# A change to a kernel

A Trainium2 kernel in raw Bass. Each change is traced through the code before it is run; then its result is given, and at the end why.

## The inputs

From the reference program:

~~~python
kernel_name = 'mk_early_fusion_d1_tok_img512_r4_4e34ba'
~~~

The reference program's inputs, by name, type and shape:

~~~text
x: float32 [8, 518, 518, 3]
txt: float32 [8, 77, 128]
L0_tok_conv_w: float32 [16, 16, 15, 128]
L0_tok_conv_b: float32 [128]
L0_tok_gamma: float32 [128]
L0_tok_beta: float32 [128]
L0_tok_dense_w: float32 [128, 128]
L0_tok_dense_b: float32 [128]
L0_attn_W_in: float32 [128, 1536]
L0_attn_b_in: float32 [1536]
L0_attn_W_out: float32 [512, 128]
L0_attn_b_out: float32 [128]
L0_ffn_pos_w: float32 [128, 1, 3]
L0_ffn_pos_b: float32 [128]
L0_ffn_qkv_w: float32 [384, 128]
L0_ffn_qkv_b: float32 [384]
L0_ffn_wo_w: float32 [128, 128]
L0_ffn_wo_b: float32 [128]
~~~

## The kernel

This version passes the check below. Parts that the changes do not touch are left out, as marked.

~~~python
from contextlib import ExitStack
import concourse.bass as bass
from concourse import mybir
B, IMG, CH = 8, 518, 3
P, D = 16, 128
G = (IMG - P) // P + 1
TXT = 77
L = G * G + TXT
NT = (L + 127) // 128
NPT = G * G // 128
LP = NT * 128
LAST = L - (NT - 1) * 128
U = P + 2
UV = U * CH
KU = 2 * UV
NK = U // 2
HA, DK = 8, 64
NP = HA // 2
HF, DF = 8, 16
TOK_EPS, EPS = 1e-3, 1e-5
NEG = -3.0e38
MASK = -1.0e9
SHIFTS = [(1, 1), (1, 0), (1, 2), (0, 1), (2, 1)]
Q_PARTS = [0, 0, 1, 1, 0, 2, 1, 2]
K_PARTS = [0, 1, 0, 1, 2, 0, 2, 1]
def tok_order():
    names = []
    for s in range(NPT + 1):
        if s < NPT:
            names.append(("XT", s))
        if s > 0:
            names.append(("Y", s - 1))
    return names + [("ZT", 0), ("H", 0)]
FILLS = (tok_order() + ["X1T"] + [("OT", i) for i in range(NT // 3)] + ["RES"] + ["X2T", "FQ", "FK", "FV"])
PER_CYCLE = [(len(FILLS) + 1) // 2, len(FILLS) // 2]
def fill(name, c):
    n = FILLS.index(name)
    return n % 2, c * PER_CYCLE[n % 2] + n // 2
STEPS = 2 * NT
TILES = {2 + (NT - 1) * hh + max(i - 1, 0): [] for hh in range(2) for i in range(NT)}
# ... lines 41 to 43 left out
NB = len(TILES)
HALF = 512
MAIN = 2 * HALF
TAIL = L - MAIN
def blocks(step):
    return [(t, k, HALF * j + 128 * k) for j, t in enumerate(TILES[step]) for k in range(t % NT + 1)]
def fours(items):
    return [items[g:g + 4] for g in range(0, len(items), 4)]
WG = fours(range(NT))
def step_events(n, sparse, causal, carried_sparse, carried_causal):
    w = [("turn_sparse", n - 2, j) for j in range(len(WG))]
    sw = [("sum_sparse", n - 2, j) for j in range(len(WG))]
    if not (sparse if n >= 2 else carried_sparse):
        w = sw = [None] * len(WG)
    c, sc = [], []
    if (causal and n - 1 in TILES) or (carried_causal and n == 0):
        count = len(fours(blocks((n - 1) % STEPS)))
        c = [("turn_causal", n - 1, j) for j in range(count)]
        sc = [("sum_causal", n - 1, j) for j in range(count)]
    c += [None] * (3 - len(c))
    sc += [None] * (3 - len(sc))
    ev = [("logits", n, 0) if sparse else None, w[0], w[1],
          ("proj_q", 0, 0) if causal and n == 0 else None,
          ("proj_v", 0, 0) if causal and n == 1 else None,
          ("scores", n, 0) if causal and n in TILES else None,
          sw[0], w[2], ("exp_all", n, 0) if sparse else None, sw[1], c[0], sw[2],
          c[1], sc[0], c[2], sc[1], sc[2],
          ("proj_k", 0, 0) if causal and n == 0 else None,
          ("proj_last", 0, 0) if causal and n == 1 else None,
          ("exp_causal", n, 0) if causal and n in TILES else None]
    return [e for e in ev if e]
def count_groups(event, n):
    if event == "scores":
        return int(TILES[n][0] % NT == NT - 1)
    return {"turn_causal": 1, "turn_sparse": 1, "proj_last": 2}.get(event, 0)
def number_groups(start, steps, *kind):
    at = {}
    for n in range(steps):
        for event in step_events(n, *kind):
            at[event] = start
            start += count_groups(*event[:2])
    return at, start
def round_groups(sparse, causal):
    return (number_groups(0, STEPS, sparse, causal, False, False)[1],
            number_groups(0, STEPS, sparse, causal, sparse, causal)[1])
def groups_before(c, p):
    own = round_groups(c != 0 if isinstance(c, int) else True, c != B if isinstance(c, int) else True)[1]
    full, alone = round_groups(True, True)[1], round_groups(False, True)[1]
    assert full % 2 == 0 and alone % 2 == 0 and own % 2 == 0
    before = 0 if isinstance(c, int) and c == 0 else (c - 1) * (NP * full) + NP * alone
    return before if isinstance(p, int) and p == 0 else before + (p - 1) * own
def plan(c, p, sparse, causal, carried):
    first = round_groups(sparse, causal)[0]
    kind = (sparse, causal, sparse and carried, causal and carried)
    steps = STEPS
    if isinstance(p, int) and p == NP:
        kind, steps = (False, False, sparse, causal), 2
    at, _end = number_groups(first if carried else 0, steps, *kind)
    return steps, kind, at, groups_before(c, p)
def build(nc, x, txt, conv_w, conv_b, gamma, beta, dense_w, dense_b, W_in, b_in, W_out, b_out,
          pos_w, pos_b, qkv_w, qkv_b, wo_w, wo_b, out):
    f32, bf16 = mybir.dt.float32, mybir.dt.bfloat16
    ALU = mybir.AluOpType
    ACT = mybir.ActivationFunctionType
    AX = mybir.AxisListType
    ctx = ExitStack()
    with ctx:
        def sb(name, shape, dt=f32):
            return ctx.enter_context(nc.sbuf_tensor(name, shape, dt))
        def sem(name):
            return ctx.enter_context(nc.semaphore(name))
        ident = sb("ident", [128, 128])
# ... lines 116 to 129 left out
        WT = sb("WT", [D, 4, D])
        X = sb("X", [128, NPT, U * UV])
        Wp = sb("Wp", [D, 3, 2, DK])
        O = sb("O", [128, NT, HA, DK])
        stack = sb("stack", [128, 2, HF, LP], bf16)
        qk = sb("qk", [128, 3, LP])
        H = sb("H", [128, NT, D])
        X1 = sb("X1", [128, NT, D])
        H1 = sb("H1", [128, NT, D])
        OUTB = sb("OUTB", [128, NT, D])
        xT = sb("xT", [128, LP])
        xpT = sb("xpT", [128, LP])
        Vf = sb("Vf", [128, NT, HF, DF + 1])
        A = sb("A", [128, 3, L])
        E1 = sb("E1", [128, 2, LP])
        PB = sb("PB", [128, LP])
        tail = sb("tail", [128, TAIL])
        PT = sb("PT", [128, 2, NT * 128])
        st = sb("st", [128, NT, 6])
        mv = sb("mv", [128, NT, 2])
        rstd = sb("rstd", [128, NT])
        vareps = sb("vareps", [128, NT])
        newton = sb("newton", [128, NT])
        negmax = sb("negmax", [128, 2, 2])
        negparts = sb("negparts", [128, 2])
        rowsum = sb("rowsum", [128, 2, 2])
        rinv = sb("rinv", [128, 2])
# ... lines 157 to 163 left out
        XT = PT
        columns = E1[:, :, :].rearrange("p a t -> p (a t)")[:, 0:6 * 128].rearrange("p (s n) -> p s n", s=6)
        Vp = qk[:, 2, :].rearrange("p (t d) -> p t d", t=NT)
        Oflat = O[:, :, :, :].rearrange("p t h d -> p (t h d)")
        parts = Oflat[:, 0:3 * LP].bitcast(bf16).rearrange("p (a s t) -> p a s t", a=2, s=3)
        qkf = qk[:, 0:2, :]
        Oc = X1
        OcT = xT
        logit_ps = ctx.enter_context(nc.psum_tensor("logit_ps", [128, 3 * HALF], f32))
        causal_ps = ctx.enter_context(nc.psum_tensor("causal_ps", [128, 4 * HALF], f32))
        out_ps = ctx.enter_context(nc.psum_tensor("out_ps", [128, HALF], f32))
        ring = [logit_ps, causal_ps]
        score_ps = causal_ps[:, 0:MAIN]
        turn_ps = [causal_ps[:, MAIN + HALF * i:MAIN + HALF * i + HALF] for i in (0, 1)]
        causal_sums = out_ps[:, 0:2 * DK]
        sparse_sums = out_ps[:, 2 * DK:2 * DK + NT * (DF + 1)].rearrange("p (t e) -> p t e", t=NT)
        scratch = nc.dram_tensor("qk_parts", (2, 3, D, LP), bf16, kind="Internal").ap()
        w_loaded = sem("w_loaded")
        fold_loaded = sem("fold_loaded")
        zeroed = sem("zeroed")
        consts = sem("consts")
        setup_v = sem("setup_v")
        setup_g = sem("setup_g")
        setup_pe = sem("setup_pe")
        setup_done = sem("setup_done")
        x_loaded = [sem(f"x_loaded{i}") for i in range(NPT)]
        x_ready = sem("x_ready")
        ring_done = [sem("ring_done0"), sem("ring_done1")]
        ring_free = [sem("ring_free0"), sem("ring_free1")]
# ... lines 193 to 210 left out
        pos_v = sem("pos_v")
        split_v = sem("split_v")
        parts_stored = sem("parts_stored")
        stacked = sem("stacked")
        logit_done = sem("logit_done")
        logit_free = sem("logit_free")
        top8 = sem("top8")
        cut8 = sem("cut8")
        top16 = sem("top16")
        cut16 = sem("cut16")
        marked = sem("marked")
        chosen = sem("chosen")
        weighed = sem("weighed")
        head_free = sem("head_free")
        frecip = sem("frecip")
        out2_done = sem("out2_done")
        out2_free = sem("out2_free")
        stored = sem("stored")
        held_v = sem("held_v")
        held_g = sem("held_g")
        held_pe = sem("held_pe")
        held_a = sem("held_a")
        def wait_copied(eng, name, c):
            buf, n = fill(name, c)
            eng.wait_ge(ring_free[buf], n + 2)
        def score_number(c, p, n):
            return c * (NP * (3 + NB)) + (p * (3 + NB) + n)
        def causal_step(c, p, step):
            return c * (NP * NB) + (p * NB + (step - 2 if step >= 0 else step))
        def step_scores(c, p, step):
            return c * (NP * (3 + NB)) + (p * (3 + NB) + (step + 1 if step >= 0 else step))
        def sparse_tile(c, p, n):
            return (c - 1) * (HF * NT) + (p * STEPS + n)
        def sums_read(m):
            return m - 2 if m - 2 in TILES or m < 2 else -1
        def hold(eng, s, value, counter):
            eng.wait_ge(s, value)
            eng.sem_inc(counter, 1)
        conv_v = conv_w.rearrange("h w c d -> w c h d")
        FIRST_LOADS, ALL_LOADS = 17, 19
# ... lines 251 to 253 left out
        def _(sp):
            def load(dst, src):
                sp.dma_start(dst, src).then_inc(w_loaded, 16)
# ... lines 257 to 282 left out
            win_v = W_in.rearrange("c (p h s d) -> p s c h d", p=NP, h=2, s=3)
            def patches(b, row, rows, j0=0, e0=0, e1=UV):
                start = x_flat[b].offset + (row * IMG * CH + j0 * P * CH - CH + e0)
                return bass.AP(x.tensor, start, [[P * CH, G - j0], [IMG * CH, rows], [1, e1 - e0]])
# ... lines 287 to 300 left out
            def store(b):
                sp.wait_ge(out2_free, b * 2 + 3)
                sp.dma_start(out[b, 0:NPT * 128, :].rearrange("(t p) d -> p t d", p=128),
                             OUTB[:, 0:NPT, :]).then_inc(stored, 16)
                sp.dma_start(out[b, NPT * 128:L, :], OUTB[0:LAST, NT - 1, :]).then_inc(stored, 16)
            def cycle(c, first, last):
                sp.wait_ge(h_free, c + 1)
# ... lines 308 to 319 left out
                sp.wait_ge(parts_stored, c * 32 + 32)
                for a, which in enumerate((Q_PARTS, K_PARTS)):
                    for r, s in enumerate(which):
                        sp.dma_start(stack[DF * r:DF * r + DF, a, :, :],
                                     scratch[a, s].rearrange("(h d) t -> d h t", h=HF)).then_inc(stacked, 16)
            load_images(0, first=True)
            cycle(0, True, False)
            with sp.Fori(1, B - 1) as c:
                cycle(c, False, False)
            cycle(B - 1, False, True)
            store(B - 1)
            sp.wait_ge(stored, B * 32 + 16)
        @block.gpsimd
        def _(pool):
            nc.gpsimd.memset(stage[:, 0:5 * NK * D], 0.0).then_inc(zeroed, 1)
            nc.gpsimd.memset(ident[:, :], 0.0).then_inc(held_g, 1)
            nc.gpsimd.memset(mask_b[:, :], 0.0).then_inc(held_g, 1)
            nc.gpsimd.memset(X[0:32, 0, 0:UV], 0.0).then_inc(held_g, 1)
            nc.gpsimd.memset(H[:, NT - 1, :], 0.0).then_inc(h_free, 1)
            nc.gpsimd.memset(xpT[:, L:LP], 0.0).then_inc(held_g, 1)
            nc.gpsimd.memset(Vf[:, :, :, DF:DF + 1], 1.0).then_inc(held_g, 1)
            pool.wait_ge(held_g, 5)
            nc.gpsimd.affine_select(out=ident[:, :], in_=ident[:, :], compare_op=ALU.not_equal, fill=1.0,
                                    base=0, pattern=[[-1, 128]], channel_multiplier=1).then_inc(consts, 1)
            nc.gpsimd.affine_select(out=mask_b[:, :], in_=mask_b[:, :], compare_op=ALU.is_ge, fill=MASK,
                                    base=0, pattern=[[-1, 128]], channel_multiplier=1).then_inc(consts, 1)
            pool.wait_ge(consts, 2)
            nc.gpsimd.tensor_copy(ident_b[:, :], ident[:, :]).then_inc(consts, 1)
            pool.wait_ge(fold_loaded, 16 * 30)
            nc.gpsimd.tensor_tensor(Wf[0:KU], fold[0:KU, 0], fold[0:KU, 1], ALU.add).then_inc(setup_g, 1)
            for s in range(2, 5):
                pool.wait_ge(setup_g, s - 1)
                nc.gpsimd.tensor_tensor(Wf[0:KU], Wf[0:KU], fold[0:KU, s], ALU.add).then_inc(setup_g, 1)
            pool.sem_inc(chosen, 2)
            def halos(c):
                if not (isinstance(c, int) and c == 0):
                    hold(pool, chosen, (c - 1) * (HF * NT) + 2, held_g)
                for i in range(NPT):
                    each = 96 if i == 0 else 64
                    hold(pool, x_loaded[i], c * each + each, held_g)
                    for r in range(4):
                        halo = X[32 * r:32 * r + 1, i, :].rearrange("p (u e) -> p u e", u=U)[:, 0:U, 0:CH]
                        last = nc.gpsimd.memset(halo, 0.0)
                    last.then_inc(x_ready, 1)
            def weights(c):
                with pool.Fori(0, HF * NT // 6) as g:
                    for k in range(6):
                        hold(pool, cut16, (c - 1) * (HF * NT) + (g * 6 + (k + 1)), held_g)
                        nc.gpsimd.tensor_scalar(A[:, k % 3, :], A[:, k % 3, :], NEG, None, ALU.is_equal
                                                ).then_inc(marked, 1)
                        pool.wait_ge(logit_free, (c - 1) * (HF * NT) + (g * 6 + (k + 2)))
                        hold(pool, marked, (c - 1) * (HF * NT) + (g * 6 + (k + 1)), held_g)
                        nc.gpsimd.tensor_tensor(A[:, k % 3, :], A[:, k % 3, :], E1[:, k % 2, 0:L], ALU.mult
                                                ).then_inc(chosen, 1)
            halos(0)
            with pool.Fori(1, B) as c:
                halos(c)
                weights(c)
            weights(B)
        def fill_wait(pe, name, c):
            buf, n = fill(name, c)
            pe.wait_ge(ring_free[buf], n + 1)
            return ring[buf], ring_done[buf]
        def chunks(start, width):
            cuts = [start] + [x for x in range(HALF, 3 * HALF, HALF) if start < x < start + width] + [start + width]
            return list(zip(cuts, cuts[1:]))
        @block.tensor
        def _(pe):
            def transposes(dst, src_of, n, rows=128):
                for t in range(n):
                    last = nc.tensor.transpose(dst[0:rows, 128 * t:128 * t + 128], src_of(t), ident[:, :])
                return last
            pe.wait_ge(consts, 3)
            pe.wait_ge(setup_v, 3)
            nc.tensor.matmul(ring[1][:, 0:D], columns[:, 0, :], dW[:, :], start=True, stop=True)
            for q in range(NP):
                last = nc.tensor.matmul(ring[1][:, HALF:HALF + D], columns[:, 1 + q, :], Wo1[:, q, :],
                                        start=(q == 0), stop=(q == NP - 1))
            last.then_inc(setup_pe, 1)
            pe.wait_ge(w_loaded, 16 * ALL_LOADS)
            for s in range(4):
                last = nc.tensor.transpose(ring[0][:, D * s:D * s + D], rawT[:, s, :], ident[:, :])
            last.then_inc(setup_pe, 1)
            pe.wait_ge(setup_done, 3)
            nc.tensor.matmul(out_ps[:, 0:D], columns[:, 5, :], WT[:, 3, :], start=True, stop=True
                             ).then_inc(setup_pe, 1)
            pe.wait_ge(setup_done, 4)
            pe.wait_ge(setup_g, 4)
            for free in (*ring_free, wp_free, score_free, sum_free, logit_free, head_free, out2_free):
                pe.sem_inc(free, 1)
            pe.sem_inc(turn_free, 2)
            def tokens(c):
                for name in tok_order():
                    kind, i = name
                    acc, done = fill_wait(pe, name, c)
                    if kind == "XT":
                        pe.wait_ge(x_ready, c * NPT + (i + 1))
                        transposes(acc, lambda t: X[:, i, KU * t:KU * t + KU], NK, KU).then_inc(done, 1)
                    elif kind == "Y":
                        wait_copied(pe, ("XT", i), c)
                        for t in range(NK):
                            last = nc.tensor.matmul(acc[:, 0:D], XT[0:KU, i % 2, 128 * t:128 * t + 128],
                                                    Wf[0:KU, t, :], start=(t == 0), stop=(t == NK - 1))
                        last.then_inc(done, 1)
                    elif kind == "ZT":
                        pe.wait_ge(z_ready, c + 1)
                        transposes(acc, lambda t: X1[:, t, :], NPT).then_inc(done, 1)
                    else:
                        wait_copied(pe, ("ZT", 0), c)
                        for t in range(NPT):
                            last = nc.tensor.matmul(acc[:, 128 * t:128 * t + 128], xT[:, 128 * t:128 * t + 128],
                                                    gW[:, :], start=True, stop=True)
                        last.then_inc(done, 1)
                acc, done = fill_wait(pe, "X1T", c)
                pe.wait_ge(x1_ready, c + 1)
                transposes(acc, lambda t: X1[:, t, :], NT).then_inc(done, 1)
                wait_copied(pe, "X1T", c)
                pe.sem_inc(held_pe, 1)
            def turn(base, n, srcs, ptlen=None):
                pe.wait_ge(turn_free, base + (n + 1))
                bank = turn_ps[n % 2]
                for j, src in enumerate(srcs):
                    w = src.shape[-1]
                    last = nc.tensor.transpose(bank[0:w, 128 * j:128 * j + 128], src, ident[:, :])
                last.then_inc(turn_done, 1)
            def copied(base, n):
                pe.wait_ge(turn_free, base + (n + 3))
            def a_round(c, p, sparse, causal, carried):
                steps, kind, at, base = plan(c, p, sparse, causal, carried)
                for m in range(steps):
                    for key in step_events(m, *kind):
                        tensor_event(c, p, m, key, sparse, causal, at, base)
            def tensor_event(c, p, m, key, sparse, causal, at, base):
                    event, n, j = key
                    if event == "logits":
                        pe.wait_ge(logit_free, sparse_tile(c, p, n) + 1)
                        h, i = 2 * p + n // NT, n % NT
                        for c0, c1 in chunks(0, L):
# ... lines 458 to 488 left out
                    elif event == "scores":
# ... lines 490 to 493 left out
                        for j, t in enumerate(TILES[n]):
# ... lines 495 to 497 left out
                            if i == NT - 1:
                                g = at[key]
                                pe.wait_ge(turn_free, base + (g + 1))
                                bank = turn_ps[g % 2]
                                nc.tensor.matmul(bank[:, 0:TAIL], q, qk[rows, 1, MAIN:L], start=True, stop=False)
                                nc.tensor.matmul(bank[:, 0:TAIL], ident_b[:, :], mask_b[:, 0:TAIL],
                                                 start=False, stop=True).then_inc(turn_done, 1)
                            width = min(128 * (i + 1), MAIN)
                            for c0, c1 in chunks(HALF * j, width):
                                diagonal = i < NT - 1 and c1 == HALF * j + width
                                last = nc.tensor.matmul(score_ps[:, c0:c1], q,
                                                        qk[rows, 1, c0 - HALF * j:c1 - HALF * j],
                                                        start=True, stop=not diagonal)
                                if order == 0 and j == 0:
                                    last.then_inc(wp_free, 1)
                            if i < NT - 1:
                                d0 = HALF * j + 128 * i
                                last = nc.tensor.matmul(score_ps[:, d0:d0 + 128], ident_b[:, :], mask_b[:, :],
                                                        start=False, stop=True)
                        last.then_inc(score_done, 1)
                    elif event == "turn_sparse":
                        if j == 0:
                            pe.wait_ge(chosen, sparse_tile(c, p, n) + 3)
                        turn(base, at[key], [A[:, n % 3, 128 * k:min(128 * k + 128, L)] for k in WG[j]])
                    elif event == "sum_sparse":
                        i, h = n % NT, 2 * p + n // NT
                        if j == 0 and causal:
                            pe.wait_ge(sum_free, causal_step(c, p, sums_read(m)) + 2)
                        if j == 0 and i == 0:
                            pe.wait_ge(head_free, (c - 1) * HF + (2 * p + (n // NT + 1)))
                        copied(base, at["turn_sparse", n, j])
                        for k in WG[j]:
                            rows = LAST if k == NT - 1 else 128
                            last = nc.tensor.matmul(sparse_sums[:, i, :], PT[0:rows, 0, 128 * k:128 * k + 128],
                                                    Vf[0:rows, k, h, :], start=(k == 0), stop=(k == NT - 1))
                        if j == len(WG) - 1:
                            last.then_inc(weighed, 1)
                    elif event == "turn_causal":
                        if j == 0:
                            pe.wait_ge(score_free, step_scores(c, p, n) + 2)
                        turn(base, at[key], [PB[:, o:o + (LAST if k == NT - 1 else 128)]
                                             for _t, k, o in fours(blocks(n % STEPS))[j]])
                    elif event == "sum_causal":
                        if j == 0:
                            pe.wait_ge(sum_free, causal_step(c, p, n) + 1)
                        copied(base, at["turn_causal", n, j])
                        groups = fours(blocks(n % STEPS))
                        for q, (t, k, _o) in enumerate(groups[j]):
                            hh, i = divmod(t, NT)
                            o = DK * TILES[n % STEPS].index(t)
                            rows = LAST if k == NT - 1 else 128
                            last = nc.tensor.matmul(causal_sums[:, o:o + DK],
                                                    PT[0:rows, 1, 512 * j + 128 * q:512 * j + 128 * q + 128],
                                                    Vp[0:rows, k, DK * hh:DK * hh + DK],
                                                    start=(k == 0), stop=(k == i))
                        if j == len(groups) - 1:
                            last.then_inc(sum_done, 1)
            def output(c):
                pe.wait_ge(head_free, (c - 1) * HF + (HF + 1))
                transposes(ring[0], lambda t: Oc[:, t, :], NT).then_inc(out2_done, 1)
                pe.wait_ge(out2_free, (c - 1) * 2 + 2)
                for t in range(NT):
                    last = nc.tensor.matmul(ring[1][:, 128 * t:128 * t + 128], OcT[:, 128 * t:128 * t + 128],
                                            WT[:, 3, :], start=True, stop=True)
                last.then_inc(out2_done, 1)
            def projections(c, first):
# ... lines 564 to 583 left out
                for s, name in enumerate(("FQ", "FK")):
# ... lines 585 to 587 left out
                    last.then_inc(done, 1)
                acc, done = fill_wait(pe, "FV", c)
                for t in range(NT):
                    last = nc.tensor.matmul(acc[:, 128 * t:128 * t + 128], xpT[:, 128 * t:128 * t + 128],
                                            WT[:, 2, :], start=True, stop=True)
                last.then_inc(done, 1)
            def sparse_inputs(c):
                pe.wait_ge(stacked, (c - 1) * 256 + 256)
                wait_copied(pe, "FV", c - 1)
            tokens(0)
            a_round(0, 0, False, True, False)
# ... lines 599 to 618 left out
        def _(act):
            def taken(name, c):
                buf, n = fill(name, c)
                act.wait_ge(ring_done[buf], n + 1)
                return ring[buf], ring_free[buf]
            def seed(c, k, n):
                act.wait_ge(ln_v, c * 21 + (7 * k + 3))
                nc.scalar.activation(rstd[:, 0:n], vareps[:, 0:n], ACT.Ln).then_inc(seeded, 1)
                act.wait_ge(seeded, c * 6 + (2 * k + 1))
                nc.scalar.activation(rstd[:, 0:n], rstd[:, 0:n], ACT.Exp, scale=-0.5).then_inc(seeded, 1)
            def tokens(c):
                for i in range(NPT):
                    acc, free = taken(("XT", i), c)
                    nc.scalar.copy(XT[0:KU, i % 2, 0:128 * NK], acc[0:KU, 0:128 * NK]).then_inc(free, 1)
                seed(c, 0, NPT)
                acc, free = taken(("ZT", 0), c)
                nc.scalar.copy(xT[:, 0:128 * NPT], acc[:, 0:128 * NPT]).then_inc(free, 1)
                seed(c, 1, NT)
                acc, free = taken("X1T", c)
                nc.scalar.copy(xT[:, :], acc[:, 0:LP]).then_inc(free, 1)
            def copy_turned(bank, slot, q0, tiles):
                short = tiles[-1] == NT - 1
                full = len(tiles) - short
                if full:
                    last = nc.scalar.copy(PT[:, slot, 128 * q0:128 * (q0 + full)], bank[:, 0:128 * full])
                if short:
                    o = 128 * (q0 + full)
                    last = nc.scalar.copy(PT[0:LAST, slot, o:o + 128], bank[0:LAST, 128 * full:128 * full + 128])
                last.then_inc(turn_free, 1)
            def a_round(c, p, sparse, causal, carried):
                steps, kind, at, base = plan(c, p, sparse, causal, carried)
                def turned(g):
                    act.wait_ge(turn_done, base + (g + 1))
                    return turn_ps[g % 2]
                def projected(s):
                    hold(act, score_done, score_number(c, p, s) + 1, held_a)
                for key in [e for m in range(steps) for e in step_events(m, *kind)]:
                    event, n, j = key
                    if event == "turn_sparse":
                        copy_turned(turned(at[key]), 0, 4 * j, WG[j])
                    elif event == "turn_causal":
                        copy_turned(turned(at[key]), 1, 4 * j, [k for _t, k, _o in fours(blocks(n % STEPS))[j]])
                    elif event == "proj_q":
                        projected(0)
                        nc.scalar.activation(qk[:, 0, 0:MAIN], score_ps, ACT.Identity, bias=bqkv[:, p, 0:1],
                                             scale=DK ** -0.5).then_inc(score_free, 1)
                    elif event == "proj_v":
                        projected(2)
                        nc.scalar.copy(qk[:, 2, 0:MAIN], score_ps).then_inc(score_free, 1)
                    elif event == "proj_k":
                        projected(1)
                        nc.scalar.activation(qk[:, 1, 0:MAIN], score_ps, ACT.Identity, bias=bqkv[:, p, 1:2],
                                             scale=1.0).then_inc(score_free, 1)
                    elif event == "proj_last":
                        bank = turned(at[key])
                        act.sem_inc(held_a, 1)
                        nc.scalar.activation(qk[:, 0, MAIN:LP], bank[:, 0:128], ACT.Identity,
                                             bias=bqkv[:, p, 0:1], scale=DK ** -0.5)
                        nc.scalar.activation(qk[:, 1, MAIN:LP], bank[:, 128:256], ACT.Identity,
                                             bias=bqkv[:, p, 1:2], scale=1.0).then_inc(turn_free, 1)
                        nc.scalar.copy(qk[:, 2, MAIN:LP], turned(at[key] + 1)[:, 0:128]).then_inc(turn_free, 1)
                    elif event == "scores" and count_groups(event, n):
                        nc.scalar.copy(tail[:, :], turned(at[key])[:, 0:TAIL]).then_inc(turn_free, 1)
                    elif event == "exp_all":
                        act.wait_ge(chosen, sparse_tile(c, p, n) + 1)
                        act.wait_ge(cut8, sparse_tile(c, p, n) + 1)
                        nc.scalar.activation(E1[:, n % 2, 0:L], logit_ps[:, 0:L], ACT.Exp,
                                             bias=negtop[:, n % 3:n % 3 + 1], scale=1.0).then_inc(logit_free, 1)
                    elif event == "exp_causal":
                        act.wait_ge(rowmax, causal_step(c, p, n) + 1)
                        s = n % 2
                        if TILES[n][0] % NT == NT - 1:
# ... lines 691 to 698 left out
            def output(c):
                act.wait_ge(out2_done, (c - 1) * 2 + 1)
                nc.scalar.copy(OcT[:, :], ring[0][:, 0:LP]).then_inc(out2_free, 1)
            def projections(c):
                for f in range(NT // 3):
                    acc, free = taken(("OT", f), c)
                    nc.scalar.copy(OTs[:, 1536 * f:1536 * f + 1536], acc[:, 0:1536]).then_inc(free, 1)
                seed(c, 2, NT)
                acc, free = taken("X2T", c)
                nc.scalar.copy(xT[:, :], acc[:, 0:LP]).then_inc(free, 1)
                for s, name in enumerate(("FQ", "FK")):
                    acc, free = taken(name, c)
# ... lines 711 to 738 left out
        def _(dve):
            def taken(name, c):
                buf, n = fill(name, c)
                dve.wait_ge(ring_done[buf], n + 1)
                return ring[buf], ring_free[buf]
            def bcast(row, n):
                return row.unsqueeze(1).broadcast_to((128, n, row.shape[-1]))
# ... lines 746 to 750 left out
            nc.vector.tensor_copy(columns[:, 5, :], fqkv[:, 2:3].broadcast_to((128, 128))).then_inc(setup_v, 1)
            nc.vector.tensor_scalar(gW[:, :], dW[:, :], cols[:, 0:1], None, ALU.mult).then_inc(setup_v, 1)
            nc.vector.tensor_scalar(bqkv[:, :, 0], bqkv[:, :, 0], DK ** -0.5, None, ALU.mult).then_inc(setup_v, 1)
            nc.vector.tensor_scalar(fqkv[:, 0:1], fqkv[:, 0:1], D ** -0.5, None, ALU.mult).then_inc(setup_v, 1)
            nc.vector.tensor_scalar(posw1[:, :], cols[:, 3:4], 1.0, None, ALU.add).then_inc(setup_v, 1)
            dve.wait_ge(setup_pe, 1)
            nc.vector.tensor_tensor(dbB[:, :], ring[1][:, 0:D], dbB[:, :], ALU.add).then_inc(setup_done, 1)
# ... lines 758 to 762 left out
            dve.wait_ge(setup_pe, 3)
            nc.vector.tensor_tensor(woB[:, :], out_ps[:, 0:D], woB[:, :], ALU.add).then_inc(setup_done, 1)
            def layernorm(src, dst, n, eps, c, k, ready):
                base = 7 * k
# ... lines 767 to 773 left out
                dve.wait_ge(ln_v, c * 21 + (base + 2))
                nc.vector.tensor_scalar(vareps[:, 0:n], mv[:, 0:n, 1], eps, None, ALU.add).then_inc(ln_v, 1)
                dve.wait_ge(seeded, c * 6 + (2 * k + 2))
                y, v, w = rstd[:, 0:n], vareps[:, 0:n], newton[:, 0:n]
# ... lines 778 to 789 left out
            def tokens(c):
                for i in range(NPT):
                    acc, free = taken(("Y", i), c)
                    nc.vector.tensor_tensor(H[:, i, :], acc[:, 0:D], convB[:, :], ALU.add).then_inc(free, 1)
                wait_copied(dve, ("Y", NPT - 2), c)
                wait_copied(dve, ("Y", NPT - 1), c)
                layernorm(H, X1, NPT, TOK_EPS, c, 0, z_ready)
                acc, free = taken(("H", 0), c)
                nc.vector.tensor_tensor(H[:, 0:NPT, :], acc[:, 0:NPT * D].rearrange("p (t d) -> p t d", t=NPT),
                                        bcast(dbB[:, :], NPT), ALU.add).then_inc(free, 1)
                dve.wait_ge(txt_loaded, c * 16 + 16)
                wait_copied(dve, ("H", 0), c)
                layernorm(H, X1, NT, EPS, c, 1, x1_ready)
                dve.wait_ge(x1_ready, c + 1)
                nc.vector.tensor_tensor(H[:, :, :], H[:, :, :], X1[:, :, :], ALU.add).then_inc(res_v, 1)
                dve.wait_ge(res_v, c * 2 + 1)
                nc.vector.tensor_tensor(H[:, :, :], H[:, :, :], bcast(boutB[:, :], NT), ALU.add).then_inc(res_v, 1)
            SMALL = 2 * 2 + NB + 2
            CARRIED = 3
            def a_round(c, p, sparse, causal, carried):
# ... lines 810 to 812 left out
                def step(ins):
                    ins.then_inc(causal_v, 1)
                    small[0] += 1
                def wait_step():
                    dve.wait_ge(causal_v, c * (NP * SMALL) + (p * SMALL + small[0]))
# ... lines 818 to 833 left out
                def causal_out(n):
# ... lines 835 to 845 left out
                    o_v = O[:, :, :, :].rearrange("p t (q e) d -> p t q e d", e=2)
                    for j, t in enumerate(tiles):
                        hh, i = divmod(t, NT)
                        last = nc.vector.tensor_scalar(o_v[:, i, pair, hh, :], causal_sums[:, DK * j:DK * j + DK],
                                                       rinv[:, j:j + 1], None, ALU.mult)
                    last.then_inc(sum_free, 1)
                for n in range(steps):
                    s = n % 3
                    T = sparse_tile(c, p, n) if sparse else None
                    if kind[3] if n < 2 else causal and n - 2 in TILES:
                        causal_out(n - 2)
                    if n == 2 and kind[2]:
                        normalise(c, 2 * p - 1)
                    if n == NT + 2 and sparse:
                        normalise(c, 2 * p)
                    if sparse:
                        hold(dve, logit_done, T + 1, held_v)
                        nc.vector.max(top[:, s, 0:8], logit_ps[:, 0:L]).then_inc(top8, 1)
                        dve.wait_ge(top8, T + 1)
                        nc.vector.tensor_scalar(negtop[:, s:s + 1], top[:, s, 0:1], -1.0, None, ALU.mult)
                    if sparse:
                        if n >= 3 or kind[2]:
                            hold(dve, weighed, T - 2, held_v)
                        nc.vector.match_replace(A[:, s, :], top[:, s, 0:8], logit_ps[:, 0:L], NEG
                                                ).then_inc(cut8, 1)
                        hold(dve, cut8, T + 1, held_v)
                        nc.vector.max(top[:, s, 8:16], A[:, s, :]).then_inc(top16, 1)
                    if causal and n in TILES:
                        row_max(n)
                    if sparse:
                        hold(dve, top16, T + 1, held_v)
                        nc.vector.match_replace(A[:, s, :], top[:, s, 8:16], A[:, s, :], NEG).then_inc(cut16, 1)
            def normalise(c, h):
                dve.wait_ge(weighed, (c - 1) * (HF * NT) + (h * NT + NT))
                nc.vector.reciprocal(rden[:, :], sparse_sums[:, :, DF]).then_inc(frecip, 1)
                dve.wait_ge(frecip, (c - 1) * HF + (h + 1))
                nc.vector.tensor_tensor(Oc[:, :, :].rearrange("p t (h d) -> p t h d", h=HF)[:, :, h, :],
                                        sparse_sums[:, :, 0:DF], rden[:, :].unsqueeze(2).broadcast_to((128, NT, DF)),
                                        ALU.mult).then_inc(head_free, 1)
            def output(c):
                normalise(c, HF - 1)
                dve.wait_ge(out2_done, (c - 1) * 2 + 2)
                dve.wait_ge(stored, (c - 1) * 32 + 16)
                dve.wait_ge(h_free, (c - 1) + 2)
                nc.vector.tensor_tensor(OUTB[:, :, :].rearrange("p t d -> p (t d)"), ring[1][:, 0:LP],
                                        H1[:, :, :].rearrange("p t d -> p (t d)"), ALU.add).then_inc(out2_free, 1)
# ... lines 892 to 937 left out
_INS = ["x", "txt", "L0_tok_conv_w", "L0_tok_conv_b", "L0_tok_gamma", "L0_tok_beta", "L0_tok_dense_w",
        "L0_tok_dense_b", "L0_attn_W_in", "L0_attn_b_in", "L0_attn_W_out", "L0_attn_b_out", "L0_ffn_pos_w",
        "L0_ffn_pos_b", "L0_ffn_qkv_w", "L0_ffn_qkv_b", "L0_ffn_wo_w", "L0_ffn_wo_b"]
def kernel(**inputs):
# ... lines 942 to 946 left out
    for name in _INS:
        a = np.ascontiguousarray(inputs[name])
        arrays[f"in_{name}"] = a
        args.append(nc.dram_tensor(f"in_{name}", a.shape, mybir.dt.from_np(a.dtype), kind="ExternalInput").ap())
    args.append(nc.dram_tensor("out_0", (B, L, D), mybir.dt.float32, kind="ExternalOutput").ap())
# ... lines 952 to 955 left out
~~~

## The check

Each version is built for the chip and then run in the instruction-level simulator with its race detector on. The run must end, and the outputs must be finite and agree with the reference within bounds. A version can fail by a data race, a semaphore race, a deadlock, NaN or inf, wrong values, a read of memory that it has not written, or a refusal by the build. The simulator fills memory that was never written with NaN and refuses most reads of bytes that still belong to an earlier tile.

## Change 1, to the kernel above

~~~diff
--- before.py
+++ after.py
@@ -67,7 +67,7 @@
           ("proj_v", 0, 0) if causal and n == 1 else None,
           ("scores", n, 0) if causal and n in TILES else None,
           sw[0], w[2], ("exp_all", n, 0) if sparse else None, sw[1], c[0], sw[2],
-          c[1], sc[0], c[2], sc[1], sc[2],
+          c[1], ("join_sums", n - 2, 0) if sw[0] else None, sc[0], c[2], sc[1], sc[2],
           ("proj_k", 0, 0) if causal and n == 0 else None,
           ("proj_last", 0, 0) if causal and n == 1 else None,
           ("exp_causal", n, 0) if causal and n in TILES else None]
@@ -141,6 +141,9 @@
         xpT = sb("xpT", [128, LP])
         Vf = sb("Vf", [128, NT, HF, DF + 1])
         A = sb("A", [128, 3, L])
+        Vh = sb("Vh", [128, 2, NT, 32])
+        split = sb("split", [128, 128])
+        join = sb("join", [128, DF + 1])
         E1 = sb("E1", [128, 2, LP])
         PB = sb("PB", [128, LP])
         tail = sb("tail", [128, TAIL])
@@ -176,6 +179,7 @@
         score_ps = causal_ps[:, 0:MAIN]
         turn_ps = [causal_ps[:, MAIN + HALF * i:MAIN + HALF * i + HALF] for i in (0, 1)]
         causal_sums = out_ps[:, 0:2 * DK]
+        split_sums = out_ps[:, 3 * 128:4 * 128]
         sparse_sums = out_ps[:, 2 * DK:2 * DK + NT * (DF + 1)].rearrange("p (t e) -> p t e", t=NT)
         scratch = nc.dram_tensor("qk_parts", (2, 3, D, LP), bf16, kind="Internal").ap()
         w_loaded = sem("w_loaded")
@@ -220,6 +224,9 @@
         cut16 = sem("cut16")
         marked = sem("marked")
         chosen = sem("chosen")
+        v_ready = sem("v_ready")
+        split_done = sem("split_done")
+        split_copied = sem("split_copied")
         weighed = sem("weighed")
         head_free = sem("head_free")
         frecip = sem("frecip")
@@ -338,12 +345,17 @@
             nc.gpsimd.memset(H[:, NT - 1, :], 0.0).then_inc(h_free, 1)
             nc.gpsimd.memset(xpT[:, L:LP], 0.0).then_inc(held_g, 1)
             nc.gpsimd.memset(Vf[:, :, :, DF:DF + 1], 1.0).then_inc(held_g, 1)
-            pool.wait_ge(held_g, 5)
+            nc.gpsimd.memset(Vh[:, :, :, :], 0.0).then_inc(held_g, 1)
+            pool.wait_ge(held_g, 6)
             nc.gpsimd.affine_select(out=ident[:, :], in_=ident[:, :], compare_op=ALU.not_equal, fill=1.0,
                                     base=0, pattern=[[-1, 128]], channel_multiplier=1).then_inc(consts, 1)
             nc.gpsimd.affine_select(out=mask_b[:, :], in_=mask_b[:, :], compare_op=ALU.is_ge, fill=MASK,
                                     base=0, pattern=[[-1, 128]], channel_multiplier=1).then_inc(consts, 1)
             pool.wait_ge(consts, 2)
+            for j in range(4):
+                nc.gpsimd.tensor_copy(join[32 * j:32 * j + 32, :], ident[32 * j:32 * j + 32, 32 * j:32 * j + DF + 1]
+                                      ).then_inc(consts, 1)
+                pool.wait_ge(consts, 3 + j)
             nc.gpsimd.tensor_copy(ident_b[:, :], ident[:, :]).then_inc(consts, 1)
             pool.wait_ge(fold_loaded, 16 * 30)
             nc.gpsimd.tensor_tensor(Wf[0:KU], fold[0:KU, 0], fold[0:KU, 1], ALU.add).then_inc(setup_g, 1)
@@ -362,13 +374,20 @@
                         last = nc.gpsimd.memset(halo, 0.0)
                     last.then_inc(x_ready, 1)
             def weights(c):
-                with pool.Fori(0, HF * NT // 6) as g:
-                    for k in range(6):
-                        hold(pool, cut16, (c - 1) * (HF * NT) + (g * 6 + (k + 1)), held_g)
+                wait_copied(pool, "FV", c - 1)
+                pool.sem_inc(held_g, 1)
+                with pool.Fori(0, NP) as p:
+                    for k in range(STEPS):
+                        if k in (0, 3):
+                            hh = k // 3
+                            hold(pool, weighed, sparse_tile(c, p, hh * NT) + 1, held_g)
+                            nc.gpsimd.tensor_copy(Vh[:, hh, :, 0:DF + 1], Vf[:, :, 2 * p + hh, :]
+                                                  ).then_inc(v_ready, 1)
+                        hold(pool, cut16, sparse_tile(c, p, k) + 1, held_g)
                         nc.gpsimd.tensor_scalar(A[:, k % 3, :], A[:, k % 3, :], NEG, None, ALU.is_equal
                                                 ).then_inc(marked, 1)
-                        pool.wait_ge(logit_free, (c - 1) * (HF * NT) + (g * 6 + (k + 2)))
-                        hold(pool, marked, (c - 1) * (HF * NT) + (g * 6 + (k + 1)), held_g)
+                        pool.wait_ge(logit_free, sparse_tile(c, p, k) + 2)
+                        hold(pool, marked, sparse_tile(c, p, k) + 1, held_g)
                         nc.gpsimd.tensor_tensor(A[:, k % 3, :], A[:, k % 3, :], E1[:, k % 2, 0:L], ALU.mult
                                                 ).then_inc(chosen, 1)
             halos(0)
@@ -389,7 +408,7 @@
                 for t in range(n):
                     last = nc.tensor.transpose(dst[0:rows, 128 * t:128 * t + 128], src_of(t), ident[:, :])
                 return last
-            pe.wait_ge(consts, 3)
+            pe.wait_ge(consts, 7)
             pe.wait_ge(setup_v, 3)
             nc.tensor.matmul(ring[1][:, 0:D], columns[:, 0, :], dW[:, :], start=True, stop=True)
             for q in range(NP):
@@ -408,6 +427,7 @@
             for free in (*ring_free, wp_free, score_free, sum_free, logit_free, head_free, out2_free):
                 pe.sem_inc(free, 1)
             pe.sem_inc(turn_free, 2)
+            pe.sem_inc(weighed, NT + 1)
             def tokens(c):
                 for name in tok_order():
                     kind, i = name
@@ -520,18 +540,24 @@
                             pe.wait_ge(chosen, sparse_tile(c, p, n) + 3)
                         turn(base, at[key], [A[:, n % 3, 128 * k:min(128 * k + 128, L)] for k in WG[j]])
                     elif event == "sum_sparse":
-                        i, h = n % NT, 2 * p + n // NT
+                        i, h = n % NT, n // NT
                         if j == 0 and causal:
                             pe.wait_ge(sum_free, causal_step(c, p, sums_read(m)) + 2)
                         if j == 0 and i == 0:
                             pe.wait_ge(head_free, (c - 1) * HF + (2 * p + (n // NT + 1)))
+                            pe.wait_ge(v_ready, (c - 1) * HF + (2 * p + (n // NT + 1)))
                         copied(base, at["turn_sparse", n, j])
-                        for k in WG[j]:
+                        for q, k in enumerate(WG[j]):
                             rows = LAST if k == NT - 1 else 128
-                            last = nc.tensor.matmul(sparse_sums[:, i, :], PT[0:rows, 0, 128 * k:128 * k + 128],
-                                                    Vf[0:rows, k, h, :], start=(k == 0), stop=(k == NT - 1))
+                            last = nc.tensor.matmul(split_sums[32 * q:32 * q + 32, :], Vh[0:rows, h % 2, k, :],
+                                                    PT[0:rows, 0, 128 * k:128 * k + 128],
+                                                    start=(k < 4), stop=(k + 4 >= NT))
                         if j == len(WG) - 1:
-                            last.then_inc(weighed, 1)
+                            last.then_inc(split_done, 1)
+                    elif event == "join_sums":
+                        pe.wait_ge(split_copied, sparse_tile(c, p, n) + 1)
+                        nc.tensor.matmul(sparse_sums[:, n % NT, :], split[:, :], join[:, :], start=True, stop=True
+                                         ).then_inc(weighed, 1)
                     elif event == "turn_causal":
                         if j == 0:
                             pe.wait_ge(score_free, step_scores(c, p, n) + 2)
@@ -656,6 +682,9 @@
                     event, n, j = key
                     if event == "turn_sparse":
                         copy_turned(turned(at[key]), 0, 4 * j, WG[j])
+                    elif event == "join_sums":
+                        act.wait_ge(split_done, sparse_tile(c, p, n) + 1)
+                        nc.scalar.copy(split[:, :], split_sums).then_inc(split_copied, 1)
                     elif event == "turn_causal":
                         copy_turned(turned(at[key]), 1, 4 * j, [k for _t, k, _o in fours(blocks(n % STEPS))[j]])
                     elif event == "proj_q":
@@ -865,7 +894,7 @@
                         nc.vector.tensor_scalar(negtop[:, s:s + 1], top[:, s, 0:1], -1.0, None, ALU.mult)
                     if sparse:
                         if n >= 3 or kind[2]:
-                            hold(dve, weighed, T - 2, held_v)
+                            hold(dve, weighed, T - 2 + (NT + 1), held_v)
                         nc.vector.match_replace(A[:, s, :], top[:, s, 0:8], logit_ps[:, 0:L], NEG
                                                 ).then_inc(cut8, 1)
                         hold(dve, cut8, T + 1, held_v)
@@ -876,7 +905,7 @@
                         hold(dve, top16, T + 1, held_v)
                         nc.vector.match_replace(A[:, s, :], top[:, s, 8:16], A[:, s, :], NEG).then_inc(cut16, 1)
             def normalise(c, h):
-                dve.wait_ge(weighed, (c - 1) * (HF * NT) + (h * NT + NT))
+                dve.wait_ge(weighed, (c - 1) * (HF * NT) + (h * NT + 2 * NT + 1))
                 nc.vector.reciprocal(rden[:, :], sparse_sums[:, :, DF]).then_inc(frecip, 1)
                 dve.wait_ge(frecip, (c - 1) * HF + (h + 1))
                 nc.vector.tensor_tensor(Oc[:, :, :].rearrange("p t (h d) -> p t h d", h=HF)[:, :, h, :],
~~~

### Trace

**1. The hunks.**
- `step_events`: new event `("join_sums", n - 2, 0)` between `c[1]` and `sc[0]`, whenever `sw[0]` exists.
- New SBUF tensors `Vh [128,2,9,32]`, `split [128,128]`, `join [128,17]`.
- `split_sums = out_ps[:, 384:512]`.
- New semaphores `v_ready`, `split_done`, `split_copied`.
- Pool setup: memset of `Vh`, `held_g` wait 5 to 6, four copies `ident` to `join`, each counted on `consts`.
- Pool `weights`: loop over `p`, 18 steps; waits on FV and `weighed`; copies `Vf` to `Vh`.
- PE: `consts` 3 to 7; `weighed` preloaded with `NT + 1`.
- PE `sum_sparse`: column-tiled matmuls into `split_sums`; `join_sums` matmul into `sparse_sums`.
- ACT `join_sums`: copy `split_sums` to `split`.
- DVE: both `weighed` waits raised by 10.

**2. Constants.** G = 502//16 + 1 = 32, L = 1101, NT = 9, LAST = 77, STEPS = 18, NP = 4, WG = [0..3], [4..7], [8]. `out_ps` is `[128, 512]` fp32, 2 KiB per partition, one bank. `causal_sums` holds columns 0:128, `sparse_sums` 128:281, `split_sums` 384:512. The columns are disjoint; the bank is shared.

**3. Setup on Pool.** Five memsets raised `held_g` before; `Vh` makes six, matching the wait. `consts`: two selects give 2, join copies give 3 to 6 with waits `3 + j`, `ident_b` gives 7, matching `pe.wait_ge(consts, 7)`. The copies read `ident` after `pool.wait_ge(consts, 2)`. `join[32j+e, e] = 1` for e < 17; the other rows get zeros from `ident`. Operands are SBUF, start partitions 0/32/64/96, fully written before PE's first read.

**4. Preload of `weighed`.** Let T = `sparse_tile`. After the join of tile t, `weighed` = t + 11. DVE `T - 2 + 10` = T + 8 means tile T-3 joined, as `T - 2` did before. `normalise`: h·9 + 19 means tile h·9 + 8 joined. Both keep their meaning.

**5. `Vh` overwrite and first read.** Take c = 1, R = 18p. At k = 0 Pool waits `weighed >= R + 1`: tile R-10 joined, the last tile of head 0 of the previous round, so slot 0 is free. At k = 3 it waits R + 10: tile R-1 joined, the last reader of slot 1. For p = 0, 1 and 10 are met by the preload. Is k = 3 a cycle? Tile R-1 is summed in PE step 1 of round p, which needs `chosen >= R + 2`, reached after Pool's tile R-1, long before k = 3. No cycle. `v_ready`: head 2p needs 2p + 1, head 2p + 1 needs 2p + 2, matching the two copies. Carried n = -2: `n // NT` = -1, `h % 2` = 1, the correct slot. Columns 17:32 of `Vh` stay zero from the memset. `wait_copied(pool, "FV", c - 1)` orders the `Vf` read after its copy, whose lines are left out.

**6. Pool counters.** `g*6 + k` over 12 trips becomes `p*18 + k` over 4: same sequence 0..71. `k % 3` and `k % 2` agree because 18 is a multiple of 6.

**7. Split matmuls.** lhsT `Vh[0:rows, slot, k, :]` is rows × 32, rhs rows × 128, output 32 partitions from `32*q`, 128 columns. Quadrant 0 takes k = 0, 4, 8; quadrant 1 k = 1, 5; quadrant 2 k = 2, 6; quadrant 3 k = 3, 7. `start=(k < 4)` and `stop=(k + 4 >= NT)` (k ≥ 5) leave k = 4 open for k = 8, correct. The Trainium skill (TensorE: Matmul & The Clock Gate) lists column tiles at 0/32/64/96 and a 4×4 packing, and also notes a quadrant 3 bug in its XBUS table; whether the builder takes base 96 is not settled by the printed lines.

**8. Written-bits.** Per the Trainium skill (PSUM — Partial Sum Buffer), `start` clears the bits of the whole bank on the quadrants written. PE order in a step: sw0, sw1, sw2, join, sc0, sc1, sc2. No `sum_causal` lies between sw0 and sw2, and the join precedes sc0, whose group ends within the step. No open group is cut.

**9. PE writes against DVE reads of the bank.** `causal_out` reads: sw0 waits `sum_free` through `sums_read(m)`, unchanged. `normalise` reads: head h-1 is normalised before `head_free` releases sw0 of tile 0 of head h, which precedes its join. Are split writes possible during `normalise(h-1)`? The next sw0 is exactly that gated one. Closed on the PE side. Next sw0 against ACT's read of `split_sums`: the join waits `split_copied` and precedes it on PE; closed.

**10. ACT read against other bank users.** ACT copy of tile n-2 runs after `split_done`. DVE `causal_out(m-2)` finished before sw0; `causal_out(m-1)` needs `sum_done` of sc in this step, after the join (its wait lines are left out). `normalise` of a head waits the join, which follows the ACT copy. PE between sw2 and the join issues only `turn_causal` into `causal_ps`. No overlap in the bank.

**11. `split` reuse.** The ACT write for tile t+1 waits `split_done` t+2, raised by a matmul after the join of t; matmuls complete in program order, so the join's read is done.

**12. Deadlock at `join_sums`.** PE order: sw1, c0, sw2, c1, join. ACT order: w0, w1, w2, exp_all, c0 copy, c1 copy, join copy, c2 copy, exp_causal. PE c1 waits `turn_free` for the group two earlier (w2), copied. ACT's join copy needs c1 turned and `split_done`, both issued before the PE join. `exp_all` of tile T waits `cut8 >= T + 1`, which needs `weighed` of T-3, joined in the previous step, and `chosen >= T + 1`. DVE at n = 2 runs `normalise(2p-1)`, needing tile R-1 joined in step 1; at n = 11 tile R+8, joined in step 10. No cycle. Carried final steps (p = NP) keep `join_sums` on both engines, with T = 70, 71.

**13. `A` slot release.** `weighed` of T-3 now rises at the join, later than the transposes reading `A`; still ordered. `PT[:, 0]` reuse: sw2 of the previous step precedes w0 on PE, unchanged.

**14. Space.** Growth per partition: 2304 + 512 + 68 = 2884 B. Printed tensors: X 8·972·4 = 31104, O 18432, stack 36864, qk 13824, six 4608 tensors 27648, PB 4608, Vf 4896, A 13212, E1 9216, PT 9216, WT 2048, Wp 1536, small ones about 1500: about 174 KB. Lines 116 to 129 and 157 to 163 are left out, so the total cannot be formed.

**15. Values.** split[32q+e, query] is the partial sum; the join gives Σq split[32q+e, query] in column e, including the ones column e = 16, the denominator. All four quadrants are written each tile, so `split` is fully defined.

**16. Weighing.** No fault follows from the printed lines. The riskiest new access is ACT's read of `split_sums` in the shared bank, closed by `act.wait_ge(split_done, ...)` and `pe.wait_ge(split_copied, ...)`. Open risks are output base partition 96 and SBUF room. The forecast is a pass.

Verdict before the run: it passes the check (chance of passing: 62 in 100).

### Result

The version failed with a data race.

~~~text
RaceCondition: Serialization hazard (Pool instruction with Q7 core 0 writing SBUF partitions 32-47 then Pool instruction with Q7 core 2 writing SBUF partitions 32-47): the earlier instruction is Pool instruction #86 and engine Pool is only synchronized with Pool instructions through #56 when the current instruction issues; two Q7 cores both reading, or both writing, the same 16 SBUF partitions at the same time can corrupt data and hang the Pool engine (seen on trn2 hardware). Make the Pool engine wait for the earlier instruction's completion before it issues the current one.
Earlier instruction:
I-718 :  PL Memset out=[dt.float32@X_set+255636:[[7776, 1], [54, 18], [1, 3]]] mode=Const constant=0 
Current instruction:
I-740 :  PL TensorCopy out=[dt.float32@Vh_set:[[576, 128], [32, 9], [1, 17]]] in=[dt.float32@Vf_set:R[Pool_tmp_747][[1224, 128], [136, 9], [1, 17]]]  update:S[v_ready]++1
~~~

## Trying a fix

The message pairs Pool #86, a halo `memset`, with the new `Vh` copy; Pool is synchronized only through #56. Offset 255636 is 32*7776 + 7*972, so the memset is r = 1 of i = 7 in `halos`. It starts at partition 32, so core 0 writes 32-47. The copy covers 128 partitions, so core 2 writes them. In the kernel before the change, `weights` began with `hold(pool, cut16, ...)`, which likely reached back to `x_ready` through PE. Change 1 puts the copy at k = 0 ahead of it, behind only `wait_copied(pool, "FV", c - 1)` and a `weighed` wait that the preload meets for c = 1, p = 0. Pool needs its own wait on the last halo. The end of `halos` suits, since `weights(B)` has no halos. The partition-32 `join` copies already wait on `consts`, and the k = 3 copy follows synchronized work.

~~~diff
--- before.py
+++ after.py
@@ -374,4 +374,5 @@
                         last = nc.gpsimd.memset(halo, 0.0)
                     last.then_inc(x_ready, 1)
+                hold(pool, x_ready, c * NPT + NPT, held_g)
             def weights(c):
                 wait_copied(pool, "FV", c - 1)
~~~

Eight increments of `x_ready` per call make `c * NPT + NPT` exact, and the last one follows every halo memset of that call, so the `Vh` copy issues with Pool synchronized past #86. The wait depends only on Pool's own earlier work, so it closes no cycle. Later increments come after it in program order. The remaining risk is a hidden second fault in the shared `out_ps` bank or in the split matmuls, which this run may not have reached. Chance of passing: 77 in 100.

The patched version passed the check.

The run confirms that the reported hazard is gone and that no further fault shows in the check; the patched version was not run on a chip. The hold makes Pool wait for real completions, so it cures the fault and keeps all of change 1. It gives up any overlap of the last halo memsets with what Pool issues next, also after `halos(0)`. A wait at the top of `weights` would need another count for `weights(B)`. What the `cut16` hold protected before rests on left-out lines, as "likely" says.

## Why change 1 failed

The rule comes from the message: two Q7 cores must not both read, or both write, the same 16 SBUF partitions at once, even in different tensors.

What protected these lines before was that the first compute instruction of `weights` stood behind `hold(pool, cut16, ...)`, which likely follows PE's `x_ready` waits in `tokens(c)`; the order of those calls is not printed.

The Trainium skill (GPSIMD Engine Reference) says consecutive Pool instructions are no barrier between cores. The message's report of harm on trn2 stands, and this version was not run on the chip.

The trace in hindsight. Step 5 checked the `Vh` copy only against PE's readers of `Vh` and the writer of `Vf`. It noted "For p = 0, 1 and 10 are met by the preload" and went on to ask only whether the wait at k = 3 makes a cycle. The wait at k = 0 therefore ordered nothing in the first trip.

No step looked at the copy's predecessor on Pool. `halos(c)` is printed directly before `weights(c)` and ends in one-partition memsets on `X[32 * r:32 * r + 1, ...]`, and in the failing version Pool never waits on `x_ready`. The diff showed the copy placed ahead of `hold(pool, cut16, ...)`. Step 3 treated `pool.wait_ge(consts, 3 + j)` between the `join` copies as a count only, though it hinted that Pool instructions on partition sub-ranges can need completion waits.

Step 16's "No fault follows from the printed lines" did not hold. The two risks it left open, output partition 96 and SBUF room, were not the fault: the patched version keeps both, and it built and passed.

To carry over. When a Pool instruction is added ahead of an existing wait, list the Pool instructions issued before it, in any tensor, whose operands start at another partition than its own. Where one of them puts a different Q7 core on the same 16 partitions, both reading or both writing, check that a Pool wait that follows its completion, or an explicit drain on Pool, stands between the two. A wait that a preload already meets on the first trip orders nothing that came after the preload on that trip.
